# A change to a kernel

A Trainium2 kernel in Tile. Each change is traced through the code before it is run; then its result is given, and at the end why.

## The inputs

From the reference program:

~~~python
kernel_name = 'mk_gnn_ffn_d1_gnn_r8_61dbb5'
~~~

The reference program's inputs, by name, type and shape:

~~~text
x: float32 [1250, 512]
src: int32 [41250]
dst: int32 [41250]
L0_gnn_W1: float32 [128, 512]
L0_gnn_b1: float32 [128]
L0_gnn_W2: float32 [64, 128]
L0_gnn_b2: float32 [64]
L0_gnn_Wd1: float32 [128, 64]
L0_gnn_bd1: float32 [128]
L0_gnn_Wd2: float32 [256, 128]
L0_gnn_bd2: float32 [256]
L0_gnn_Wd3: float32 [512, 256]
L0_gnn_bd3: float32 [512]
L0_ffn_expert_weights: float32 [512, 2]
L0_ffn_expert_indices: int32 [512, 2]
L0_ffn_w1: float32 [8, 512, 256]
L0_ffn_w2: float32 [8, 256, 512]
~~~

## The kernel

This version passes the check below. Parts that the changes do not touch are left out, as marked.

~~~python
from contextlib import ExitStack
import concourse.bass as bass
import concourse.tile as tile
from concourse import mybir
from concourse.masks import make_identity
from concourse._compat import with_exitstack
F32 = mybir.dt.float32
F16 = mybir.dt.float16
BF16 = mybir.dt.bfloat16
U16 = mybir.dt.uint16
I32 = mybir.dt.int32
AF = mybir.ActivationFunctionType
OP = mybir.AluOpType
P = 128
LN_EPS = 1e-5
def kernel_body(tc, *args):
    nc = tc.nc
    with tc.tile_pool(name="flag", bufs=1) as pool:
        flag = pool.tile([1, 1], I32, name="flag")
        sorted_path(tc, flag, *args)
        missed = nc.values_load(flag[0:1, 0:1], min_val=0, max_val=1)
        with tc.If(missed == 1):
            general_path(tc, *args)
GN = 6
SL = 256
WIN = 896
GB = 8
SG = 16
LATE = 2
TW = 16
DBL = 384
# ... lines 32 to 54 left out
):
    nc = tc.nc
    N, D = x.shape
    E = src.shape[0]
    HID = W1T.shape[1]
    LAT = W2T.shape[1]
    D1 = Wd1T.shape[1]
    D2 = Wd2T.shape[1]
    NT = (N + P - 1) // P
    KD = D // P
    K2 = D2 // P
    TOK, TOPK = ew.shape
    TT = TOK // P
    NE, _, FF = w1.shape
    KF = FF // P
    assert HID == P and D1 == P and D == 512 and TOK == 512 and 2 * LAT == P
    NG = (N + GN - 1) // GN
    LASTG = (NG - 1) // SG * SG
    CG = (NG + 1) // 2
    NK = GN * NT
    HT = SL // P
    DS = 21
    NS = CG // DS
    assert HT == 2 and CG <= P and CG % DS == 0 and NT <= TW and GB * NK <= 512
    assert LATE * NT % 4 == 0 and NK % 4 == 0 and DBL % P == 0 and DBL % (SG * GN) == 0
    def rows(t):
        return min(P, N - t * P)
    NF = N // P
    chunks = [(c, min(512, N - c)) for c in range(0, N, 512)]
    WAHEAD = 3
    ctx.enter_context(tc.manual_schedule())
    const = ctx.enter_context(tc.tile_pool(name="const", bufs=1))
    big = ctx.enter_context(tc.tile_pool(name="big", bufs=1))
    wring = ctx.enter_context(tc.tile_pool(name="wring", bufs=WAHEAD))
    work = ctx.enter_context(tc.tile_pool(name="work", bufs=2))
    dram = ctx.enter_context(tc.tile_pool(name="dram", bufs=1, space=bass.MemoryType.DRAM))
    held = ctx.enter_context(tc.tile_pool(name="held", bufs=len(chunks), space=bass.MemoryType.PSUM))
    graph_only = ctx.enter_context(ExitStack())
    graph = graph_only.enter_context(tc.tile_pool(name="graph", bufs=1))
    ohp = graph_only.enter_context(tc.tile_pool(name="ohp", bufs=3))
    accs = graph_only.enter_context(tc.tile_pool(name="accs", bufs=2, space=bass.MemoryType.PSUM))
    mixed = graph_only.enter_context(tc.tile_pool(name="mixed", bufs=3, space=bass.MemoryType.PSUM))
    def held_bank(name):
        return held.tile([P, 512], F32, tag="held", name=name)
    def bank(name):
        return mixed.tile([P, 512], F32, tag="mixed", name=name)
    slope = (GN * E) // N
    half = WIN // 2
    last = E - WIN
    win = graph.tile([CG, 2, WIN], I32)
    rest = []
    for c in range(2):
        starts = [min(max(slope * (c * CG + p) - half, 0), last) for p in range(CG)]
        inner = [p for p in range(CG) if 0 < starts[p] < last]
        lo, hi = inner[0], inner[0] + len(inner) // 16 * 16
        cuts = sorted({0, lo, hi, inner[-1] + 1, CG})
        for a, b in zip(cuts[:-1], cuts[1:]):
            step = starts[a + 1] - starts[a] if b - a > 1 else 0
            assert all(starts[p] == starts[a] + step * (p - a) for p in range(a, b))
            piece = (
                win[a:b, c, :],
                bass.AP(tensor=dst.tensor, offset=dst.offset + starts[a], ap=[[step, b - a], [1, WIN]]),
            )
            if a == lo:
                nc.sync.dma_start(out=piece[0], in_=piece[1])
            else:
                rest.append(piece)
    for to, of in rest:
        nc.scalar.dma_start(out=to, in_=of)
    xs = big.tile([P, NT, D], F32)
    W1s = const.tile([P, KD, HID], F32)
    for t in range(NT):
        nc.sync.dma_start(out=xs[: rows(t), t, :], in_=x[t * P : t * P + rows(t)])
        if t == 0:
            nc.sync.dma_start(out=W1s, in_=W1T.rearrange("(k p) f -> p k f", p=P))
    W2s = const.tile([P, LAT], F32)
    nc.sync.dma_start(out=W2s, in_=W2T)
    Wd1s = const.tile([P, D1], F32)
    for k in range(2):
        nc.sync.dma_start(out=Wd1s[k * LAT : (k + 1) * LAT, :], in_=Wd1T)
    def column(a, n, name):
        t = const.tile([n, 1], F32, name=name)
        nc.sync.dma_start(out=t, in_=a.rearrange("(p o) -> p o", o=1))
        return t
    b1r = const.tile([1, HID], F32)
    nc.sync.dma_start(out=b1r, in_=b1.rearrange("(o f) -> o f", o=1))
    b2s = const.tile([P, 1], F32)
    bd1s = column(bd1, D1, "bd1s")
    bd2s = [column(bd2[k * P : (k + 1) * P], P, f"bd2s{k}") for k in range(K2)]
    gi = const.tile([CG, 2], F32)
    nc.gpsimd.iota(
        gi, pattern=[[CG, 2]], base=0, channel_multiplier=1, allow_small_or_imprecise_dtypes=True
    )
    iota_m = const.tile([P, P], F16)
    nc.gpsimd.iota(
        iota_m, pattern=[[1, P]], base=0, channel_multiplier=0, allow_small_or_imprecise_dtypes=True
    )
    iota_n = const.tile([P, GN, NT], F16)
    nc.gpsimd.iota(
        iota_n,
        pattern=[[TW, GN], [1, NT]],
        base=0,
        channel_multiplier=0,
        allow_small_or_imprecise_dtypes=True,
    )
    iota_n = iota_n.rearrange("p i t -> p (i t)")
    ident = const.tile([P, P], F32)
    make_identity(nc, ident)
    node0 = const.tile([CG, 2], F32)
    nc.vector.tensor_scalar(node0, gi, float(GN), None, op0=OP.mult)
    first = const.tile([CG, 2], F32)
    nc.vector.tensor_scalar(first, gi, float(slope), float(half), op0=OP.mult, op1=OP.subtract)
    nc.vector.tensor_scalar(first, first, 0.0, float(last), op0=OP.max, op1=OP.min)
    lead = const.tile([CG, 2, 2], F32)
    nc.vector.tensor_scalar(lead[:, 0, :], gi, -float(GN), None, op0=OP.mult)
    nc.vector.tensor_scalar(lead[:, 1, :], gi, -float(GN * TW), None, op0=OP.mult)
    ones16 = const.tile([P, 1], F16)
    nc.vector.memset(ones16, 1.0)
    ones = const.tile([P, 1], F32)
    nc.vector.memset(ones, 1.0)
    eps = const.tile([P, 1], F32)
    nc.vector.memset(eps, LN_EPS)
    warm = const.tile([P, 1], F32)
    nc.scalar.activation(warm, eps, AF.Sqrt)
    nc.vector.memset(b2s, 0.0)
    nc.sync.dma_start(out=b2s[:LAT], in_=b2.rearrange("(p o) -> p o", o=1))
    ident16 = const.tile([P, P], F16)
    nc.vector.tensor_copy(ident16, ident)
    identb = const.tile([P, P], BF16)
    nc.vector.tensor_copy(identb, ident)
    mv = const.tile([P, NT, 2], F32)
    dcol = const.tile([P, NT], F32)
    hs = graph.tile([P, NT, HID], F32)
    h2 = graph.tile([P, NT, LAT], F32)
    if NF < NT:
        edge = rows(NF) // 32 * 32
        nc.vector.memset(mv[edge:, NF, :], 1.0)
        nc.vector.memset(dcol[edge:, NF:], 1.0)
        nc.vector.memset(hs[edge:, NF, :], 0.0)
        nc.vector.memset(h2[edge:, NF, :], 0.0)
    lates = [graph.tile([P, SG, NK], F16, name=f"on1_{i}") for i in range(3)]
    for late in lates:
        nc.vector.memset(late, 0.0)
    iota_d = graph.tile([P, 2, HT * CG, GN], F16)
    for c in range(2):
        nc.vector.tensor_copy(
            iota_d[:, c], iota_m[:, :GN].unsqueeze(1).broadcast_to([P, HT * CG, GN])
        )
    nc.vector.memset(iota_d[:, 0, CG:, :LATE], -1.0)
    nc.vector.memset(iota_d[:, 1, CG:LASTG, :LATE], -1.0)
    less = const.tile([CG, 2], F32)
    begin = const.tile([CG, 2], I32)
    sg = graph.tile([CG, 2, SL], I32)
    dg = graph.tile([CG, 2, SL], I32)
    winh = win.bitcast(U16).rearrange("p c (w two) -> p c w two", two=2)
    for c in range(2):
        junk = graph.tile([CG, WIN], F16, tag="junk", name=f"junk{c}")
# ... lines 212 to 228 left out
        for a, to in ((dst, dg), (src, sg)):
# ... lines 230 to 235 left out
    PER = 512 // HID
    products = [held_bank(f"ph{j}") for j in range((NT + PER - 1) // PER)]
    def statistics(t):
        r = rows(t)
        st = work.tile([P, 6], F32, tag="st", name=f"st{t}")
        nc.vector.bn_stats(st[:r], xs[:r, t, :])
        nc.vector.bn_aggr(mv[:r, t, :], st[:r])
    xTs = {}
    def turned(t):
        r = rows(t)
        xc = work.tile([P, D], F32, tag="xc", name=f"xc{t}")
        nc.scalar.activation(xc[:r], xs[:r, t, :], AF.Identity, bias=mv[:r, t, 0:1], scale=-1.0)
        pt = bank(f"pt{t}").rearrange("p (k r) -> p k r", k=KD)
        for k in range(KD):
            nc.tensor.transpose(pt[:, k, :r], xc[:r, k * P : (k + 1) * P], ident[:r, :r])
        xTs[t] = work.tile([P, KD, P], F32, tag="xT", name=f"xT{t}")
        nc.scalar.copy(xTs[t][:, :, :r], pt[:, :, :r])
    def product(t):
        r = rows(t)
        xT = xTs.pop(t)
        to = products[t // PER][:r, (t % PER) * HID : (t % PER + 1) * HID]
        for k in range(KD):
            nc.tensor.matmul(to, xT[:, k, :r], W1s[:, k, :], start=(k == 0), stop=(k == KD - 1))
    keys_m = graph.tile([P, 2 * CG, HT, 4], F16)
    keys_n = graph.tile([P, 2 * CG, HT, 4], F16)
    keys_d = graph.tile([P, 2, HT * CG, 2], F16)
    def keys(c):
        def new(dt, name):
            return graph.tile([CG, SL], dt, tag=name, name=f"{name}{c}")
        key_d = new(F16, "key_d")
        nc.scalar.activation(key_d, dg[:, c, :], AF.Identity, bias=lead[:, 0, c : c + 1])
        scaled = new(F32, "scaled")
        nc.scalar.activation(
            scaled, dg[:, c, :], AF.Identity, bias=lead[:, 1, c : c + 1], scale=float(TW)
        )
        hi7 = new(I32, "hi7")
        nc.vector.tensor_single_scalar(hi7, sg[:, c, :], 7, op=OP.logical_shift_right)
        key_m = new(F16, "key_m")
        nc.vector.scalar_tensor_tensor(
            key_m, hi7, float(-P), sg[:, c, :], op0=OP.mult, op1=OP.add
        )
        key_n = new(F16, "key_n")
        nc.vector.tensor_tensor(key_n, scaled, hi7, op=OP.add)
        return key_m, key_n, key_d
    def turn_keys(c, key_m, key_n, key_d):
        for key, to, name, copy in (
            (key_m, keys_m, "m", nc.scalar.copy),
            (key_n, keys_n, "n", nc.scalar.copy if c else nc.vector.tensor_copy),
            (key_d, keys_d, "d", nc.scalar.copy),
        ):
            pk = bank(f"pk{name}{c}")
            for h in range(HT):
                nc.tensor.matmul(
                    pk[:, h * CG : (h + 1) * CG],
                    key[:, h * P : (h + 1) * P],
                    ident16[:CG, :CG],
                    start=True,
                    stop=True,
                )
            view = pk[:, : HT * CG]
            if name == "d":
                copy(to[:, c], view.unsqueeze(2).broadcast_to([P, HT * CG, 2]))
            else:
                view = view.rearrange("p (h g) -> p g h", h=HT)
                copy(to[:, c * CG : (c + 1) * CG], view.unsqueeze(3).broadcast_to([P, CG, HT, 4]))
    deg = const.tile([DS * GN, 2 * NS], F32)
    dinv = graph.tile([DS * GN, 2 * NS], F32)
    root = graph.tile([DS * GN, 2 * NS], F32)
    lines = dram.tile([2, 2 * CG * GN], F32, name="lines")
    drow = big.tile([P, N], F32)
    rrow = win.rearrange("p c w -> p (c w)").bitcast(F32)[0:1, :N]
    ohd = graph.tile([P, 2, CG * HT, GN], F16)
    def degree_rows(c):
        nc.vector.tensor_tensor(
            ohd[:, c].rearrange("p j (a f) -> p j a f", f=2),
            iota_d[:, c].rearrange("p j (a f) -> p j a f", f=2),
            keys_d[:, c].unsqueeze(2).broadcast_to([P, CG * HT, GN // 2, 2]),
            op=OP.is_equal,
        )
    def degree_sums():
        pd = bank("pd")
        for c in range(2):
            parts = ohd[:, c].rearrange("p (h s g) i -> p s h (g i)", g=DS, h=HT)
            for s in range(NS):
                for h in range(HT):
                    nc.tensor.matmul(
                        pd[: DS * GN, c * NS + s : c * NS + s + 1],
                        parts[:, s, h],
                        ones16,
                        start=(h == 0),
                        stop=(h == HT - 1),
                    )
        nc.scalar.copy(deg, pd[: DS * GN, : 2 * NS])
        nc.scalar.activation(root, deg, AF.Sqrt, bias=ones[: DS * GN])
    def degree_lines():
        nc.vector.reciprocal(dinv, root)
        line = lines[0]
        nc.sync.dma_start(out=line.rearrange("(s q) -> q s", q=DS * GN), in_=dinv)
        nc.sync.dma_start(out=lines[1].rearrange("(s q) -> q s", q=DS * GN), in_=root)
        nc.sync.dma_start(out=dcol[:, :NF], in_=line[: NF * P].rearrange("(t p) -> p t", p=P))
        if NF < NT:
            nc.sync.dma_start(
                out=dcol[: rows(NF), NF : NF + 1], in_=line[NF * P : N].rearrange("(p o) -> p o", o=1)
            )
        nc.sync.dma_start(out=rrow, in_=lines[1:2, :N])
        nc.sync.dma_start(
            out=drow, in_=bass.AP(tensor=line.tensor, offset=line.offset, ap=[[0, P], [1, N]])
        )
    cuts = []
    def cut(h, parts, name):
        r, n = h.shape[0], h.free_size()
        low = work.tile([P, 512], F32, tag="low32", name=f"low{name}")[:r, :n]
        low = low.rearrange("p (a b) -> p a b", b=h.shape[2])
        nc.scalar.copy(parts[0], h)
        def middle():
            nc.vector.tensor_sub(low, h, parts[0])
            nc.scalar.copy(parts[1], low)
        cuts.append(middle)
        cuts.append(lambda: nc.vector.tensor_sub(parts[2], low, parts[1]))
    def cut_on(n):
        for _ in range(min(n, len(cuts))):
            cuts.pop(0)()
    hp = [graph.tile([P, NT, HID], BF16, name=f"hp{i}") for i in range(3)]
    scale = const.tile([P, NT], F32)
    dcol2 = const.tile([P, NT], F32)
    sd = const.tile([P, NT], F32)
    def scales():
        nc.scalar.activation(sd, mv[:, :, 1], AF.Sqrt, bias=eps)
        nc.vector.reciprocal(scale, sd)
        nc.vector.scalar_tensor_tensor(scale, scale, -1.0, dcol, op0=OP.mult, op1=OP.mult)
        nc.vector.tensor_mul(dcol2, dcol, dcol)
    def scaled_parts(j):
        ts = range(j * PER, min(NT, (j + 1) * PER))
        for t in ts:
            r = rows(t)
            nc.scalar.mul(
                hs[:r, t, :],
                products[j][:r, (t - ts[0]) * HID : (t - ts[0] + 1) * HID],
                scale[:r, t : t + 1],
            )
        s = slice(ts[0], ts[-1] + 1)
        cut(hs[:, s, :], [q[:, s, :] for q in hp], f"h{j}")
    T = big.tile([P, NT, NG * GN], BF16)
    supers = [(g, min(SG, NG - g)) for g in range(0, NG, SG)]
    def onehot(to, iota, key):
        n = iota.shape[1]
        j = key.shape[1]
        nc.vector.tensor_tensor(
            to.rearrange("p j (a f) -> p j a f", f=4),
            iota.rearrange("p (a f) -> p a f", f=4).unsqueeze(1).broadcast_to([P, j, n // 4, 4]),
            key.unsqueeze(2).broadcast_to([P, j, n // 4, 4]),
            op=OP.is_equal,
        )
    def source_rows(g0, ng):
        om = ohp.tile([P, SG * HT, P], F16, tag="om", name=f"om{g0}")
        km = keys_m.rearrange("p g h f -> p (g h) f")
        onehot(om[:, : ng * HT], iota_m, km[:, g0 * HT : (g0 + ng) * HT])
        return om
    def target_rows(g0, ng):
        on0 = ohp.tile([P, SG, NK], F16, tag="on0", name=f"on0_{g0}")
        onehot(on0[:, :ng], iota_n, keys_n[:, g0 : g0 + ng, 0, :])
        on1 = lates[g0 // SG % len(lates)]
        n0 = LATE * NT if g0 < LASTG else 0
        onehot(on1[:, :ng, n0:], iota_n[:, n0:], keys_n[:, g0 : g0 + ng, 1, :])
        return on0, on1
    def count(g0, ng, oh, at):
        om, on0, on1 = oh
        acc = accs.tile([P, 512], F32, tag="acc", name=f"acc{g0}")
        for g in range(ng):
            n0 = g * NK
            nc.tensor.matmul(
                acc[:, n0 : n0 + NK], om[:, (at + g) * HT, :], on0[:, at + g, :], start=True, stop=False
            )
            nc.tensor.matmul(
                acc[:, n0 : n0 + NK],
                om[:, (at + g) * HT + 1, :],
                on1[:, at + g, :],
                start=False,
                stop=True,
            )
        nc.scalar.copy(
            T[:, :, g0 * GN : (g0 + ng) * GN],
            acc[:, : ng * NK].rearrange("p (d t) -> p t d", t=NT),
        )
    pieces = []
    def fill(n):
        for _ in range(min(n, len(pieces))):
            pieces.pop(0)()
    h1T = graph.tile([P, N], F32)
    h2hm = big.tile([P, NT, 2 * LAT], BF16)
    h2lo = big.tile([P, NT, LAT], BF16)
    def spread(ps, c, w, t, stationaries, start, stop):
        r = rows(t)
        lo, hi = max(c, t * P), min(c + w, t * P + r)
        whole = [(s, m, T[:r, t, c : c + w], 0, w) for s, m in stationaries]
        loops = []
        if hi > lo:
            loop = identb[:r, lo - t * P : hi - t * P]
            loops = [(s, m, loop, lo - c, hi - c) for s, m in stationaries]
        order = whole + loops if start else loops + whole[::-1]
        for i, (s, m, moving, a, b) in enumerate(order):
            nc.tensor.matmul(
                ps[:m, a:b],
                s[:r, t, :m],
                moving,
                start=start and i == 0,
                stop=stop and i == len(order) - 1,
            )
    def first_layer(c, w, between):
        box = {}
        def part(t):
            if t == 0:
                box["ps"] = bank(f"l1_{c}")
                nc.tensor.matmul(
                    box["ps"][:, :w], b1r, rrow[:, c : c + w], start=True, stop=False
                )
            spread(box["ps"], c, w, t, [(q, HID) for q in hp], False, t == NT - 1)
        def finish():
            nc.scalar.activation(h1T[:, c : c + w], box["ps"][:, :w], AF.Relu)
        def second():
            p2 = bank(f"p2_{c}")
            ts = range(c // P, (c + w + P - 1) // P)
            for t in ts:
                r = rows(t)
                j = (t - ts[0]) * LAT
                nc.tensor.matmul(
                    p2[:r, j : j + LAT], h1T[:, t * P : t * P + r], W2s, start=True, stop=True
                )
                nc.scalar.mul(h2[:r, t, :], p2[:r, j : j + LAT], dcol2[:r, t : t + 1])
            s = slice(ts[0], ts[-1] + 1)
            cut(h2[:, s, :], [h2hm[:, s, :LAT], h2hm[:, s, LAT:], h2lo[:, s, :]], f"g{c}")
        pieces.extend([lambda t=t: part(t) for t in range(NT)])
        pieces.append(finish)
        pieces.extend(between)
        pieces.append(second)
    sums = {}
    def second_parts(c, w, ts):
        def part(t):
            if t == 0:
                sums[c] = held_bank(f"l2_{c}")
            spread(sums[c], c, w, t, [(h2hm, 2 * LAT), (h2lo, LAT)], t == 0, t == NT - 1)
        return [lambda t=t: part(t) for t in ts]
    Wd2s = const.tile([P, D2], F32)
    Wd3s = const.tile([P, K2, D], F32)
    bd3s = const.tile([P, D], F32)
    ews = const.tile([P, TT, TOPK], F32)
    eis = const.tile([P, TT, TOPK], I32)
    expert_w = {}
    def load_expert(e):
        if e < NE:
            a = wring.tile([P, KD, FF], F32, tag="w1", name=f"w1_{e}")
            nc.sync.dma_start(out=a, in_=w1[e].rearrange("(k p) f -> p k f", p=P))
            b = wring.tile([P, KF, D], F32, tag="w2", name=f"w2_{e}")
            nc.sync.dma_start(out=b, in_=w2[e].rearrange("(k p) f -> p k f", p=P))
            expert_w[e] = (a, b)
    for t in range(2):
        statistics(t)
        turned(t)
    made_keys = keys(0)
    statistics(2)
    turn_keys(0, *made_keys)
    for t in range(2):
        product(t)
    made = {0: (source_rows(*supers[0]), *target_rows(*supers[0]))}
    made_keys = keys(1)
    late_keys = made_keys
    nc.sync.dma_start(out=Wd2s, in_=Wd2T)
    nc.sync.dma_start(out=Wd3s, in_=Wd3T.rearrange("(k p) f -> p k f", p=P))
    nc.sync.dma_start(
        out=bd3s, in_=bass.AP(tensor=bd3.tensor, offset=bd3.offset, ap=[[0, P], [1, D]])
    )
    nc.sync.dma_start(out=ews, in_=ew.rearrange("(t p) k -> p t k", p=P))
    nc.sync.dma_start(out=eis, in_=ei.rearrange("(t p) k -> p t k", p=P))
    def weights():
        for e in range(WAHEAD):
            load_expert(e)
    def both(f, *ts):
        return [lambda t=t: f(t) for t in ts]
    plan = {
        (0, 0): both(turned, 2) + [lambda: turn_keys(1, *late_keys)],
        (0, 2): both(statistics, 3),
        (0, 1): both(product, 2),
        (0, 3): both(statistics, 4) + both(degree_rows, 0, 1),
        (1, 0): [degree_sums] + both(turned, 3),
        (1, 2): [degree_lines] + both(statistics, 5),
        (1, 1): both(product, 3) + both(turned, 4),
        (1, 3): both(statistics, 6) + [weights],
        (2, 0): both(product, 4) + both(turned, 5),
        (2, 2): both(statistics, 7),
        (2, 1): both(product, 5) + both(turned, 6),
        (2, 3): both(statistics, 8, 9),
        (3, 0): both(product, 6) + both(turned, 7),
        (3, 2): [scales],
        (3, 1): both(product, 7) + both(turned, 8) + both(scaled_parts, 0),
        (4, 0): both(product, 8) + both(turned, 9) + both(scaled_parts, 1),
        (4, 1): both(product, 9) + both(scaled_parts, 2),
    }
    done = 0
    for k, (g0, ng) in enumerate(supers):
        om, on0, on1 = made.pop(k)
        for at in range(0, SG, GB):
            if k + 1 < len(supers):
                if at == 0:
                    ahead = (source_rows(*supers[k + 1]),)
                else:
                    made[k + 1] = (*ahead, *target_rows(*supers[k + 1]))
            if at < ng:
                count(g0 + at, min(GB, ng - at), (om, on0, on1), at)
            for step in plan.get((k, at // GB), ()):
                step()
            if k > 4:
                fill(3)
            cut_on(2)
            for step in plan.get((k, 2 + at // GB), ()):
                step()
        ready = min(N, (g0 + ng) * GN)
        if ready - done >= DBL and ready < N:
            first_layer(done, ready - done, [])
            done = ready
    begun = done // P
    c0, c1, c2 = chunks
    first_layer(done, N - done, second_parts(*c0, range(begun)))
    pieces.extend(second_parts(*c1, range(begun)))
    while pieces:
        fill(1)
        cut_on(1)
    cut_on(2)
    pieces.extend(second_parts(*c0, range(begun, NT)))
    pieces.extend(second_parts(*c1, range(begun, NT)))
    fill(NT - begun)
    graph_only.close()
    post = ctx.enter_context(tc.tile_pool(name="post", bufs=1))
    psum = ctx.enter_context(tc.tile_pool(name="psum", bufs=5, space=bass.MemoryType.PSUM))
    def bank(name):
        return psum.tile([P, 512], F32, tag="ps", name=name)
    covered = const.tile([DS * GN, 1], F32)
    for t in range(NT):
        r = rows(t)
        nc.vector.tensor_add(xs[:r, t, :], xs[:r, t, :], bd3s[:r])
    z, y1, y2 = {}, {}, {}
    def latent(c, w):
        u = work.tile([P, 512], F32, tag="u", name=f"u2_{c}")
        nc.vector.tensor_mul(u[:, :w], sums[c][:, :w], drow[:, c : c + w])
        z[c] = work.tile([P, 512], F32, tag="z", name=f"z{c}")
        nc.scalar.activation(z[c][:, :w], u[:, :w], AF.Identity, bias=b2s)
    def decode1(c, w):
        p1 = bank(f"pd1_{c}")
        nc.tensor.matmul(p1[:, :w], Wd1s, z[c][:, :w], start=True, stop=True)
        y1[c] = work.tile([P, 512], F32, tag="y1", name=f"y1_{c}")
        nc.scalar.activation(y1[c][:, :w], p1[:, :w], AF.Relu, bias=bd1s)
    def decode2(c, w):
        y2[c] = post.tile([P, K2, 512], F32, tag=f"y2_{c}", name=f"y2_{c}")
        for k in range(K2):
            p2 = bank(f"pd2_{c}_{k}")
            nc.tensor.matmul(
                p2[:, :w], Wd2s[:, k * P : (k + 1) * P], y1[c][:, :w], start=True, stop=True
            )
            nc.scalar.activation(y2[c][:, k, :w], p2[:, :w], AF.Relu, bias=bd2s[k])
    def decode3(c, t):
        r = rows(t)
# ... lines 596 to 607 left out
    x2T = post.tile([P, KD, TOK], F32)
    x2 = post.tile([P, TT, D], F32)
    mv2 = post.tile([P, TT, 2], F32)
    sd2 = post.tile([P, TT], F32)
    rs2 = post.tile([P, TT], F32)
    def second_stats(t):
        st = work.tile([P, 6], F32, tag="st", name=f"st2_{t}")
        nc.vector.bn_stats(st, xs[:, t, :])
        nc.vector.bn_aggr(mv2[:, t, :], st)
    def second_norm():
        nc.scalar.activation(sd2, mv2[:, :, 1], AF.Sqrt, bias=eps)
        nc.vector.reciprocal(rs2, sd2)
        for t in range(TT):
            nc.vector.tensor_scalar(
                x2[:, t, :],
                xs[:, t, :],
                mv2[:, t, 0:1],
                rs2[:, t : t + 1],
                op0=OP.subtract,
                op1=OP.mult,
            )
    def second_turn(t):
        pt = bank(f"qt{t}").rearrange("p (k r) -> p k r", k=KD)
        for k in range(KD):
            nc.tensor.transpose(pt[:, k, :], x2[:, t, k * P : (k + 1) * P], ident)
        nc.scalar.copy(x2T[:, :, t * P : (t + 1) * P], pt)
    eif = const.tile([P, TT * TOPK], F32)
    cw = const.tile([P, NE, TT], F32)
    def router():
        nc.vector.tensor_copy(eif, eis.rearrange("p t k -> p (t k)"))
        for e in range(NE):
            m = work.tile([P, TT, TOPK], F32, tag="cm", name=f"cm{e}")
# ... lines 640 to 648 left out
    def expert(e):
        hT = post.tile([P, KF, TOK], F32, tag=f"hT{e % 2}", name=f"hT{e}")
# ... lines 651 to 690 left out
    second_norm()
    decode1(*c1)
    fill(len(pieces))
    latent(*c2)
    decode2(*c1)
    router()
    decode1(*c2)
    for t in range(TT, 2 * TT):
        decode3(c1[0], t)
    for t in range(TT):
        second_turn(t)
    decode2(*c2)
    for t in range(2 * TT, NT):
        decode3(c2[0], t)
    hT = expert(0)
    for e in range(NE):
        ahead = expert(e + 1) if e + 1 < NE else None
        combine(e, hT)
        load_expert(e + WAHEAD)
        hT = ahead
    pc = bank("pc")
    nc.vector.tensor_reduce(covered, deg, mybir.AxisListType.X, OP.add)
    nc.tensor.matmul(pc[0:1, 0:1], covered, ones[: DS * GN], start=True, stop=True)
    nc.vector.tensor_scalar(flag, pc[0:1, 0:1], float(E), None, op0=OP.not_equal)
@with_exitstack
def general_path(
# ... lines 717 to 721 left out
    W1T: bass.AP,
    b1: bass.AP,
    W2T: bass.AP,
    b2: bass.AP,
    Wd1T: bass.AP,
    bd1: bass.AP,
    Wd2T: bass.AP,
    bd2: bass.AP,
    Wd3T: bass.AP,
    bd3: bass.AP,
# ... lines 732 to 736 left out
):
    nc = tc.nc
    N, D = x.shape
    E = src.shape[0]
    HID = W1T.shape[1]
    LAT = W2T.shape[1]
    D1 = Wd1T.shape[1]
    D2 = Wd2T.shape[1]
    NT = (N + P - 1) // P
    NPAD = NT * P
    KD = D // P
    K2 = D2 // P
    TOK, TOPK = ew.shape
    TT = TOK // P
    NE, _, FF = w1.shape
    KF = FF // P
    assert HID == P and D1 == P and D == 512 and TOK == 512
    def rows(t):
        return min(P, N - t * P)
    chunks = [(c, min(512, N - c)) for c in range(0, N, 512)]
    NB = 3
    WB = (N + NB - 1) // NB
    blocks = [(b * WB, min(WB, N - b * WB)) for b in range(NB)]
    WAHEAD = 3
    const = ctx.enter_context(tc.tile_pool(name="gconst", bufs=1))
    big = ctx.enter_context(tc.tile_pool(name="gbig", bufs=1))
    wring = ctx.enter_context(tc.tile_pool(name="gwring", bufs=WAHEAD))
    ohp = ctx.enter_context(tc.tile_pool(name="gohp", bufs=2))
    work = ctx.enter_context(tc.tile_pool(name="gwork", bufs=2))
    psum = ctx.enter_context(tc.tile_pool(name="gpsum", bufs=8, space=bass.MemoryType.PSUM))
    def bank(name):
        return psum.tile([P, 512], F32, tag="ps", name=name)
    EC = (E + P - 1) // P
# ... lines 770 to 772 left out
    edges_i = const.tile([P, 2, EC], I32)
# ... lines 774 to 786 left out
    iota = const.tile([P, NPAD], F16)
# ... lines 788 to 790 left out
    ident = const.tile([P, P], F32)
    make_identity(nc, ident)
    ones = const.tile([P, P], F32)
    nc.vector.memset(ones, 1.0)
    eps = const.tile([P, 1], F32)
    nc.vector.memset(eps, LN_EPS)
    edges = const.tile([P, 2, EC], F32)
    nc.vector.tensor_copy(edges, edges_i)
    xs = big.tile([P, NT, D], F32)
    NF = N // P
# ... lines 801 to 803 left out
    W1s = const.tile([P, KD, HID], F32)
    nc.scalar.dma_start(out=W1s, in_=W1T.rearrange("(k p) f -> p k f", p=P))
    W2s = const.tile([P, LAT], F32)
    nc.scalar.dma_start(out=W2s, in_=W2T)
    Wd1s = const.tile([LAT, D1], F32)
    nc.scalar.dma_start(out=Wd1s, in_=Wd1T)
    Wd2s = const.tile([P, D2], F32)
    nc.scalar.dma_start(out=Wd2s, in_=Wd2T)
    Wd3s = const.tile([P, K2, D], F32)
    nc.scalar.dma_start(out=Wd3s, in_=Wd3T.rearrange("(k p) f -> p k f", p=P))
    def column(a, n, name):
        t = const.tile([n, 1], F32, name=name)
        nc.scalar.dma_start(out=t, in_=a.rearrange("(p o) -> p o", o=1))
        return t
    b1s = column(b1, HID, "b1s")
    b2s = column(b2, LAT, "b2s")
    bd1s = column(bd1, D1, "bd1s")
    bd2s = [column(bd2[k * P : (k + 1) * P], P, f"bd2s{k}") for k in range(K2)]
    bd3s = const.tile([P, D], F32)
# ... lines 823 to 825 left out
    ews = const.tile([P, TT, TOPK], F32)
    nc.scalar.dma_start(out=ews, in_=ew.rearrange("(t p) k -> p t k", p=P))
    eis = const.tile([P, TT, TOPK], I32)
    nc.scalar.dma_start(out=eis, in_=ei.rearrange("(t p) k -> p t k", p=P))
    expert_w = {}
    def load_expert(e):
        if e < NE:
            a = wring.tile([P, KD, FF], F32, tag="w1", name=f"w1_{e}")
            nc.sync.dma_start(out=a, in_=w1[e].rearrange("(k p) f -> p k f", p=P))
            b = wring.tile([P, KF, D], F32, tag="w2", name=f"w2_{e}")
            nc.sync.dma_start(out=b, in_=w2[e].rearrange("(k p) f -> p k f", p=P))
            expert_w[e] = (a, b)
    for e in range(WAHEAD):
        load_expert(e)
    def normalised(t, r, name):
        st = work.tile([P, 6], F32, tag="st", name=f"{name}st{t}")
        nc.vector.bn_stats(st[:r], xs[:r, t, :])
        mv = work.tile([P, 2], F32, tag="mv", name=f"{name}mv{t}")
        nc.vector.bn_aggr(mv[:r], st[:r])
        sd = work.tile([P, 1], F32, tag="sd", name=f"{name}sd{t}")
        nc.scalar.activation(sd[:r], mv[:r, 1:2], AF.Sqrt, bias=eps[:r])
        rs = work.tile([P, 1], F32, tag="rs", name=f"{name}rs{t}")
        nc.vector.reciprocal(rs[:r], sd[:r])
        xn = work.tile([P, D], F32, tag="xn", name=f"{name}xn{t}")
# ... lines 850 to 853 left out
    def transposed(xn, r, to, name):
        pt = bank(name).rearrange("p (k r) -> p k r", k=KD)
        for k in range(KD):
            nc.tensor.transpose(pt[:, k, :r], xn[:r, k * P : (k + 1) * P], ident[:r, :r])
        nc.scalar.copy(to, pt[:, :, :r])
    hs = big.tile([P, NT, HID], F32)
    def first_product(t):
        r = rows(t)
        xn = normalised(t, r, "a")
        xT = work.tile([P, KD, P], F32, tag="xT", name=f"xT{t}")
        transposed(xn, r, xT[:, :, :r], f"pt{t}")
        ph = bank(f"ph{t}")
        for k in range(KD):
            nc.tensor.matmul(
                ph[:r, :HID], xT[:, k, :r], W1s[:, k, :], start=(k == 0), stop=(k == KD - 1)
            )
        nc.scalar.copy(hs[:r, t, :], ph[:r, :HID])
        nc.gpsimd.tensor_add(xs[:r, t, :], xs[:r, t, :], bd3s[:r])
    for t in range(NT):
        first_product(t)
    T = big.tile([P, NT, N], F32)
    nc.vector.memset(T, 0.0)
    with tc.For_i(0, EC, 1) as j:
        ohs = ohp.tile([P, NPAD], F16, name="ohs")
        nc.vector.tensor_scalar(ohs, iota, edges[:, 0, bass.ds(j, 1)], None, op0=OP.is_equal)
        ohd = ohp.tile([P, NPAD], F16, name="ohd")
# ... lines 880 to 887 left out
    degp = big.tile([P, NPAD], F32)
# ... lines 889 to 897 left out
    def inverse_root(to, ps, name):
        n = to.shape[1]
        sq = work.tile([P, 512], F32, tag="sq", name=name)
        nc.scalar.activation(sq[:, :n], ps[:, :n], AF.Sqrt)
        nc.vector.reciprocal(to, sq[:, :n])
    dcol = const.tile([P, NT], F32)
    pd = bank("pdcol")
# ... lines 905 to 909 left out
    drow = big.tile([P, N], F32)
    for c, w in chunks:
        pr = bank(f"pdrow{c}")
        nc.tensor.matmul(pr[:, :w], ones, degp[:, c : c + w], start=True, stop=True)
        inverse_root(drow[:, c : c + w], pr, f"sqr{c}")
    def spread(h, m, c, w, name):
        ps = bank(name)
        for t in range(NT):
            r = rows(t)
            nc.tensor.matmul(
                ps[:m, :w], h[:r, t, :m], T[:r, t, c : c + w], start=(t == 0), stop=(t == NT - 1)
            )
        u = work.tile([P, 512], F32, tag="u", name=f"u{name}")
        nc.vector.tensor_mul(u[:m, :w], ps[:m, :w], drow[:m, c : c + w])
        return u
# ... lines 925 to 927 left out
    h1T = big.tile([P, N], F32)
    h2 = big.tile([P, NT, LAT], F32)
# ... lines 930 to 941 left out
    eif = const.tile([P, TT * TOPK], F32)
    nc.vector.tensor_copy(eif, eis.rearrange("p t k -> p (t k)"))
    cw = const.tile([P, NE, TT], F32)
    for e in range(NE):
        m = work.tile([P, TT, TOPK], F32, tag="cm", name=f"cm{e}")
# ... lines 947 to 955 left out
    def decode(c, w):
        u = spread(h2, LAT, c, w, f"l2_{c}")
        zT = work.tile([LAT, 512], F32, tag="zT", name=f"zT{c}")
# ... lines 959 to 961 left out
        y1 = work.tile([P, 512], F32, tag="y1", name=f"y1_{c}")
        nc.scalar.activation(y1[:, :w], p1[:, :w], AF.Relu, bias=bd1s)
        y2 = work.tile([P, K2, 512], F32, tag="y2", name=f"y2_{c}")
# ... lines 965 to 984 left out
    x2T = big.tile([P, KD, TOK], F32)
    def second_norm():
        for t in range(TT):
            xn = normalised(t, P, "b")
            transposed(xn, P, x2T[:, :, t * P : (t + 1) * P], f"qt{t}")
    def expert(e):
        hT = work.tile([P, KF, TOK], F32, tag="hT", name=f"hT{e}")
# ... lines 992 to 1029 left out
_TRANSPOSED = {"L0_gnn_W1", "L0_gnn_W2", "L0_gnn_Wd1", "L0_gnn_Wd2", "L0_gnn_Wd3"}
_INS = [
# ... lines 1032 to 1036 left out
def kernel(**inputs):
# ... lines 1038 to 1044 left out
    for name in _INS:
# ... lines 1046 to 1048 left out
        args.append(
            nc.dram_tensor(f"in_{name}_dram", a.shape, _mybir.dt.from_np(a.dtype), kind="ExternalInput").ap()
        )
    shape = _np.shape(inputs["x"])
    args.append(nc.dram_tensor("out_dram", shape, _mybir.dt.float32, kind="ExternalOutput").ap())
# ... lines 1054 to 1058 left out
~~~

## The check

Each version is built for the chip and then run in the instruction-level simulator with its race detector on. The run must end, and the outputs must be finite and agree with the reference within bounds. A version can fail by a data race, a semaphore race, a deadlock, NaN or inf, wrong values, a read of memory that it has not written, or a refusal by the build. The simulator fills memory that was never written with NaN and refuses most reads of bytes that still belong to an earlier tile. Tile gives a tile its slot at its first write; tiles of one tag take their slots in the order in which the code first writes them, while other ready work may be reordered; a deadlock over slots is found when the kernel is built. The race detector takes semaphore waits and drains, with what follows from them, as order. Queue order serves between TensorE's matmuls and transposes, except in the row-tile case below; on another engine it does not order a compute instruction's write after an earlier compute instruction's read, whatever the distance. It also counts as data races, when nothing orders them, two engines on one PSUM bank and 32-partition quadrant, reads included; two matmuls from different row tiles of one tiling mode into one bank and quadrant; and two Pool instructions in which different Q7 cores both read or both write the same 16 partitions, the cores being counted from each operand's start partition. A wait on an engine's compute instruction covers its earlier compute instructions. Most reads of SBUF or PSUM bytes last written under another tensor's name are refused, padding included.

## Change 1, to the kernel above

~~~diff
--- before.py
+++ after.py
@@ -73,9 +73,7 @@
     CG = (NG + 1) // 2
     NK = GN * NT
     HT = SL // P
-    DS = 21
-    NS = CG // DS
-    assert HT == 2 and CG <= P and CG % DS == 0 and NT <= TW and GB * NK <= 512
+    assert HT == 2 and CG <= P and NT <= TW and GB * NK <= 512
     assert LATE * NT % 4 == 0 and NK % 4 == 0 and DBL % P == 0 and DBL % (SG * GN) == 0
     def rows(t):
         return min(P, N - t * P)
@@ -123,24 +121,13 @@
         nc.scalar.dma_start(out=to, in_=of)
     xs = big.tile([P, NT, D], F32)
     W1s = const.tile([P, KD, HID], F32)
-    for t in range(NT):
-        nc.sync.dma_start(out=xs[: rows(t), t, :], in_=x[t * P : t * P + rows(t)])
+    SOON = 5
+    def load_x(t, q):
+        q.dma_start(out=xs[: rows(t), t, :], in_=x[t * P : t * P + rows(t)])
+    for t in range(SOON):
+        load_x(t, nc.sync)
         if t == 0:
             nc.sync.dma_start(out=W1s, in_=W1T.rearrange("(k p) f -> p k f", p=P))
-    W2s = const.tile([P, LAT], F32)
-    nc.sync.dma_start(out=W2s, in_=W2T)
-    Wd1s = const.tile([P, D1], F32)
-    for k in range(2):
-        nc.sync.dma_start(out=Wd1s[k * LAT : (k + 1) * LAT, :], in_=Wd1T)
-    def column(a, n, name):
-        t = const.tile([n, 1], F32, name=name)
-        nc.sync.dma_start(out=t, in_=a.rearrange("(p o) -> p o", o=1))
-        return t
-    b1r = const.tile([1, HID], F32)
-    nc.sync.dma_start(out=b1r, in_=b1.rearrange("(o f) -> o f", o=1))
-    b2s = const.tile([P, 1], F32)
-    bd1s = column(bd1, D1, "bd1s")
-    bd2s = [column(bd2[k * P : (k + 1) * P], P, f"bd2s{k}") for k in range(K2)]
     gi = const.tile([CG, 2], F32)
     nc.gpsimd.iota(
         gi, pattern=[[CG, 2]], base=0, channel_multiplier=1, allow_small_or_imprecise_dtypes=True
@@ -176,13 +163,13 @@
     nc.vector.memset(eps, LN_EPS)
     warm = const.tile([P, 1], F32)
     nc.scalar.activation(warm, eps, AF.Sqrt)
-    nc.vector.memset(b2s, 0.0)
-    nc.sync.dma_start(out=b2s[:LAT], in_=b2.rearrange("(p o) -> p o", o=1))
     ident16 = const.tile([P, P], F16)
     nc.vector.tensor_copy(ident16, ident)
     identb = const.tile([P, P], BF16)
     nc.vector.tensor_copy(identb, ident)
     mv = const.tile([P, NT, 2], F32)
+    deg = const.tile([P, NT], F32)
+    root = const.tile([P, NT], F32)
     dcol = const.tile([P, NT], F32)
     hs = graph.tile([P, NT, HID], F32)
     h2 = graph.tile([P, NT, LAT], F32)
@@ -190,6 +177,8 @@
         edge = rows(NF) // 32 * 32
         nc.vector.memset(mv[edge:, NF, :], 1.0)
         nc.vector.memset(dcol[edge:, NF:], 1.0)
+        nc.vector.memset(root[edge:, NF:], 1.0)
+        nc.vector.memset(deg[edge:, NF:], 0.0)
         nc.vector.memset(hs[edge:, NF, :], 0.0)
         nc.vector.memset(h2[edge:, NF, :], 0.0)
     lates = [graph.tile([P, SG, NK], F16, name=f"on1_{i}") for i in range(3)]
@@ -268,6 +257,9 @@
         nc.scalar.activation(
             scaled, dg[:, c, :], AF.Identity, bias=lead[:, 1, c : c + 1], scale=float(TW)
         )
+        if c == 0:
+            for t in range(SOON, NT):
+                load_x(t, nc.scalar)
         hi7 = new(I32, "hi7")
         nc.vector.tensor_single_scalar(hi7, sg[:, c, :], 7, op=OP.logical_shift_right)
         key_m = new(F16, "key_m")
@@ -298,50 +290,53 @@
             else:
                 view = view.rearrange("p (h g) -> p g h", h=HT)
                 copy(to[:, c * CG : (c + 1) * CG], view.unsqueeze(3).broadcast_to([P, CG, HT, 4]))
-    deg = const.tile([DS * GN, 2 * NS], F32)
-    dinv = graph.tile([DS * GN, 2 * NS], F32)
-    root = graph.tile([DS * GN, 2 * NS], F32)
-    lines = dram.tile([2, 2 * CG * GN], F32, name="lines")
+    line = dram.tile([NT * P], F32, name="line")
     drow = big.tile([P, N], F32)
     rrow = win.rearrange("p c w -> p (c w)").bitcast(F32)[0:1, :N]
-    ohd = graph.tile([P, 2, CG * HT, GN], F16)
+    ohd = graph.tile([P, HT, 2 * CG, GN], F16)
     def degree_rows(c):
         nc.vector.tensor_tensor(
-            ohd[:, c].rearrange("p j (a f) -> p j a f", f=2),
-            iota_d[:, c].rearrange("p j (a f) -> p j a f", f=2),
-            keys_d[:, c].unsqueeze(2).broadcast_to([P, CG * HT, GN // 2, 2]),
+            ohd[:, :, c * CG : (c + 1) * CG].rearrange("p h g (a f) -> p h g a f", f=2),
+            iota_d[:, c].rearrange("p (h g) (a f) -> p h g a f", h=HT, f=2),
+            keys_d[:, c]
+            .rearrange("p (h g) f -> p h g f", h=HT)
+            .unsqueeze(3)
+            .broadcast_to([P, HT, CG, GN // 2, 2]),
             op=OP.is_equal,
         )
+    nodes = ohd.rearrange("p h g i -> p h (g i)")
     def degree_sums():
         pd = bank("pd")
-        for c in range(2):
-            parts = ohd[:, c].rearrange("p (h s g) i -> p s h (g i)", g=DS, h=HT)
-            for s in range(NS):
-                for h in range(HT):
-                    nc.tensor.matmul(
-                        pd[: DS * GN, c * NS + s : c * NS + s + 1],
-                        parts[:, s, h],
-                        ones16,
-                        start=(h == 0),
-                        stop=(h == HT - 1),
-                    )
-        nc.scalar.copy(deg, pd[: DS * GN, : 2 * NS])
-        nc.scalar.activation(root, deg, AF.Sqrt, bias=ones[: DS * GN])
-    def degree_lines():
-        nc.vector.reciprocal(dinv, root)
-        line = lines[0]
-        nc.sync.dma_start(out=line.rearrange("(s q) -> q s", q=DS * GN), in_=dinv)
-        nc.sync.dma_start(out=lines[1].rearrange("(s q) -> q s", q=DS * GN), in_=root)
-        nc.sync.dma_start(out=dcol[:, :NF], in_=line[: NF * P].rearrange("(t p) -> p t", p=P))
-        if NF < NT:
-            nc.sync.dma_start(
-                out=dcol[: rows(NF), NF : NF + 1], in_=line[NF * P : N].rearrange("(p o) -> p o", o=1)
-            )
-        nc.sync.dma_start(out=rrow, in_=lines[1:2, :N])
+        for t in range(NT):
+            r = rows(t)
+            for h in range(HT):
+                nc.tensor.matmul(
+                    pd[:r, t : t + 1],
+                    nodes[:, h, t * P : t * P + r],
+                    ones16,
+                    start=(h == 0),
+                    stop=(h == HT - 1),
+                )
+        for r, ts in ((P, slice(0, NF)), (rows(NT - 1), slice(NF, NT))):
+            nc.scalar.activation(root[:r, ts], pd[:r, ts], AF.Sqrt, bias=ones[:r])
+            nc.scalar.copy(deg[:r, ts], pd[:r, ts])
+    def degree_row():
+        for c, w in chunks:
+            pr = bank(f"pr{c}")
+            for h in range(HT):
+                nc.tensor.matmul(
+                    pr[0:1, :w], ones16, nodes[:, h, c : c + w], start=(h == 0), stop=(h == HT - 1)
+                )
+            nc.scalar.activation(rrow[:, c : c + w], pr[0:1, :w], AF.Sqrt, bias=ones[0:1])
+    def degree_inverse():
+        nc.vector.reciprocal(dcol, root)
+        nc.vector.tensor_mul(dcol2, dcol, dcol)
+        nc.sync.dma_start(out=line.rearrange("(t p) -> p t", p=P), in_=dcol)
         nc.sync.dma_start(
             out=drow, in_=bass.AP(tensor=line.tensor, offset=line.offset, ap=[[0, P], [1, N]])
         )
     cuts = []
+    slot = [0]
     def cut(h, parts, name):
         r, n = h.shape[0], h.free_size()
         low = work.tile([P, 512], F32, tag="low32", name=f"low{name}")[:r, :n]
@@ -350,20 +345,25 @@
         def middle():
             nc.vector.tensor_sub(low, h, parts[0])
             nc.scalar.copy(parts[1], low)
-        cuts.append(middle)
-        cuts.append(lambda: nc.vector.tensor_sub(parts[2], low, parts[1]))
-    def cut_on(n):
-        for _ in range(min(n, len(cuts))):
-            cuts.pop(0)()
+            cuts.append((slot[0], lambda: nc.vector.tensor_sub(parts[2], low, parts[1])))
+        cuts.append((slot[0], middle))
+    def cut_on():
+        ready = [c for c in cuts if c[0] < slot[0]][:2]
+        for c in ready:
+            cuts.remove(c)
+            c[1]()
+        slot[0] += 1
     hp = [graph.tile([P, NT, HID], BF16, name=f"hp{i}") for i in range(3)]
     scale = const.tile([P, NT], F32)
     dcol2 = const.tile([P, NT], F32)
     sd = const.tile([P, NT], F32)
-    def scales():
-        nc.scalar.activation(sd, mv[:, :, 1], AF.Sqrt, bias=eps)
-        nc.vector.reciprocal(scale, sd)
-        nc.vector.scalar_tensor_tensor(scale, scale, -1.0, dcol, op0=OP.mult, op1=OP.mult)
-        nc.vector.tensor_mul(dcol2, dcol, dcol)
+    def deviations(a, b):
+        nc.scalar.activation(sd[:, a:b], mv[:, a:b, 1], AF.Sqrt, bias=eps)
+    def scales(a, b):
+        nc.vector.reciprocal(scale[:, a:b], sd[:, a:b])
+        nc.vector.scalar_tensor_tensor(
+            scale[:, a:b], scale[:, a:b], -1.0, dcol[:, a:b], op0=OP.mult, op1=OP.mult
+        )
     def scaled_parts(j):
         ts = range(j * PER, min(NT, (j + 1) * PER))
         for t in ts:
@@ -441,7 +441,7 @@
                 start=start and i == 0,
                 stop=stop and i == len(order) - 1,
             )
-    def first_layer(c, w, between):
+    def first_layer(c, w):
         box = {}
         def part(t):
             if t == 0:
@@ -461,12 +461,14 @@
                 nc.tensor.matmul(
                     p2[:r, j : j + LAT], h1T[:, t * P : t * P + r], W2s, start=True, stop=True
                 )
+            for t in ts:
+                r = rows(t)
+                j = (t - ts[0]) * LAT
                 nc.scalar.mul(h2[:r, t, :], p2[:r, j : j + LAT], dcol2[:r, t : t + 1])
             s = slice(ts[0], ts[-1] + 1)
             cut(h2[:, s, :], [h2hm[:, s, :LAT], h2hm[:, s, LAT:], h2lo[:, s, :]], f"g{c}")
         pieces.extend([lambda t=t: part(t) for t in range(NT)])
         pieces.append(finish)
-        pieces.extend(between)
         pieces.append(second)
     sums = {}
     def second_parts(c, w, ts):
@@ -488,17 +490,38 @@
             b = wring.tile([P, KF, D], F32, tag="w2", name=f"w2_{e}")
             nc.sync.dma_start(out=b, in_=w2[e].rearrange("(k p) f -> p k f", p=P))
             expert_w[e] = (a, b)
-    for t in range(2):
-        statistics(t)
-        turned(t)
-    made_keys = keys(0)
+    statistics(0)
+    turned(0)
+    statistics(1)
+    turned(1)
+    product(0)
     statistics(2)
-    turn_keys(0, *made_keys)
-    for t in range(2):
-        product(t)
+    turned(2)
+    product(1)
+    first_keys = keys(0)
+    statistics(3)
+    turn_keys(0, *first_keys)
+    turned(3)
+    product(2)
     made = {0: (source_rows(*supers[0]), *target_rows(*supers[0]))}
-    made_keys = keys(1)
-    late_keys = made_keys
+    statistics(4)
+    late_keys = keys(1)
+    W2s = const.tile([P, LAT], F32)
+    nc.sync.dma_start(out=W2s, in_=W2T)
+    Wd1s = const.tile([P, D1], F32)
+    for k in range(2):
+        nc.sync.dma_start(out=Wd1s[k * LAT : (k + 1) * LAT, :], in_=Wd1T)
+    def column(a, n, name):
+        t = const.tile([n, 1], F32, name=name)
+        nc.sync.dma_start(out=t, in_=a.rearrange("(p o) -> p o", o=1))
+        return t
+    b1r = const.tile([1, HID], F32)
+    nc.sync.dma_start(out=b1r, in_=b1.rearrange("(o f) -> o f", o=1))
+    b2s = const.tile([P, 1], F32)
+    nc.vector.memset(b2s, 0.0)
+    nc.sync.dma_start(out=b2s[:LAT], in_=b2.rearrange("(p o) -> p o", o=1))
+    bd1s = column(bd1, D1, "bd1s")
+    bd2s = [column(bd2[k * P : (k + 1) * P], P, f"bd2s{k}") for k in range(K2)]
     nc.sync.dma_start(out=Wd2s, in_=Wd2T)
     nc.sync.dma_start(out=Wd3s, in_=Wd3T.rearrange("(k p) f -> p k f", p=P))
     nc.sync.dma_start(
@@ -511,24 +534,22 @@
             load_expert(e)
     def both(f, *ts):
         return [lambda t=t: f(t) for t in ts]
+    SPLIT = PER * (NT // PER)
     plan = {
-        (0, 0): both(turned, 2) + [lambda: turn_keys(1, *late_keys)],
-        (0, 2): both(statistics, 3),
-        (0, 1): both(product, 2),
-        (0, 3): both(statistics, 4) + both(degree_rows, 0, 1),
-        (1, 0): [degree_sums] + both(turned, 3),
-        (1, 2): [degree_lines] + both(statistics, 5),
-        (1, 1): both(product, 3) + both(turned, 4),
-        (1, 3): both(statistics, 6) + [weights],
-        (2, 0): both(product, 4) + both(turned, 5),
-        (2, 2): both(statistics, 7),
-        (2, 1): both(product, 5) + both(turned, 6),
-        (2, 3): both(statistics, 8, 9),
-        (3, 0): both(product, 6) + both(turned, 7),
-        (3, 2): [scales],
-        (3, 1): both(product, 7) + both(turned, 8) + both(scaled_parts, 0),
-        (4, 0): both(product, 8) + both(turned, 9) + both(scaled_parts, 1),
-        (4, 1): both(product, 9) + both(scaled_parts, 2),
+        (0, 0): both(product, 3) + [lambda: turn_keys(1, *late_keys)],
+        (0, 2): both(statistics, 5),
+        (0, 1): both(turned, 4, 5),
+        (0, 3): both(statistics, 6) + both(degree_rows, 0, 1),
+        (1, 0): both(product, 4) + [degree_sums] + both(turned, 6),
+        (1, 2): [degree_inverse] + both(statistics, 7),
+        (1, 1): both(product, 5) + both(turned, 7) + [lambda: deviations(0, SPLIT)],
+        (1, 3): both(statistics, 8) + [lambda: scales(0, SPLIT), weights],
+        (2, 0): both(product, 6) + both(turned, 8) + both(scaled_parts, 0),
+        (2, 2): both(statistics, 9),
+        (2, 1): both(product, 7) + both(turned, 9) + [lambda: deviations(SPLIT, NT)],
+        (2, 3): [lambda: scales(SPLIT, NT)],
+        (3, 0): both(product, 8) + both(scaled_parts, 1),
+        (3, 1): both(product, 9) + both(scaled_parts, 2) + [degree_row],
     }
     done = 0
     for k, (g0, ng) in enumerate(supers):
@@ -543,23 +564,28 @@
                 count(g0 + at, min(GB, ng - at), (om, on0, on1), at)
             for step in plan.get((k, at // GB), ()):
                 step()
-            if k > 4:
-                fill(3)
-            cut_on(2)
+            cut_on()
+            if k > 3:
+                fill(3 if k < 8 else 4)
             for step in plan.get((k, 2 + at // GB), ()):
                 step()
         ready = min(N, (g0 + ng) * GN)
         if ready - done >= DBL and ready < N:
-            first_layer(done, ready - done, [])
+            first_layer(done, ready - done)
             done = ready
+    c0, c1, c2 = chunks
     begun = done // P
-    c0, c1, c2 = chunks
-    first_layer(done, N - done, second_parts(*c0, range(begun)))
+    fill(len(pieces))
+    first_layer(done, N - done)
+    last = pieces.pop()
+    pieces.extend(second_parts(*c0, range(begun)))
+    pieces.insert(len(pieces) - begun // 2, last)
     pieces.extend(second_parts(*c1, range(begun)))
     while pieces:
         fill(1)
-        cut_on(1)
-    cut_on(2)
+        cut_on()
+    while cuts:
+        cut_on()
     pieces.extend(second_parts(*c0, range(begun, NT)))
     pieces.extend(second_parts(*c1, range(begun, NT)))
     fill(NT - begun)
@@ -568,7 +594,7 @@
     psum = ctx.enter_context(tc.tile_pool(name="psum", bufs=5, space=bass.MemoryType.PSUM))
     def bank(name):
         return psum.tile([P, 512], F32, tag="ps", name=name)
-    covered = const.tile([DS * GN, 1], F32)
+    covered = const.tile([P, 1], F32)
     for t in range(NT):
         r = rows(t)
         nc.vector.tensor_add(xs[:r, t, :], xs[:r, t, :], bd3s[:r])
@@ -710,7 +736,7 @@
         hT = ahead
     pc = bank("pc")
     nc.vector.tensor_reduce(covered, deg, mybir.AxisListType.X, OP.add)
-    nc.tensor.matmul(pc[0:1, 0:1], covered, ones[: DS * GN], start=True, stop=True)
+    nc.tensor.matmul(pc[0:1, 0:1], covered, ones, start=True, stop=True)
     nc.vector.tensor_scalar(flag, pc[0:1, 0:1], float(E), None, op0=OP.not_equal)
 @with_exitstack
 def general_path(
~~~

### Trace

1. Hunks in order.
   - `DS`, `NS` and the `CG % DS` assertion go.
   - x loads: tiles 0..4 stay on sync; tiles 5.. go on the scalar queue inside `keys(0)`.
   - The small weights `W2s`, `Wd1s`, `b1r`, `b2s`, `bd1s`, `bd2s` move down, behind `keys(1)`.
   - `deg` and `root` become const [P, NT], with edge memsets; `dinv` goes.
   - `line` is a DRAM tile [NT*P]; `ohd` is [P, HT, 2*CG, GN]; `degree_rows` gets five-dimensional views.
   - `degree_sums` writes `pd[:r, t]`; `degree_row` makes `rrow` through three `pr` banks; `degree_inverse` makes `dcol`, `dcol2` and `drow`.
   - Cuts carry a slot number; `scales` is split; `second` runs its matmuls first; the prologue, plan, fills and tail are reordered; `covered` is [P, 1].

2. Sizes. The plan runs statistics 0..9, so NT = 10, and there are three chunks. The old assertion `CG % 21 == 0` with NT = 10 gives CG = 105, NG 209 or 210, N in 1249..1260. Take N = 1250: NG = 209, NF = 9, rows(9) = 98, edge 96, and 14 supers. `nodes` has 2*105*6 = 1260 columns, so the slice 1152:1250 and the chunk 1024:1250 lie inside.

3. Does the new `ohd` order number nodes correctly? Flat (g i) is (c*CG+g)*6+i, which is the node number. `pk[:, h*CG + g]` fills `keys_d`, and both `iota_d` and `keys_d` are split "(h g)", which matches. The -1 memsets act on the same h*CG+g index, so the masks still hit the same entries.

4. Is the `is_equal` legal? Shapes are [128, 2, 105, 3, 2], four free dimensions, where the old form had three. The Trainium skill's page on DVE scalar operands names a tensor-tensor layout of three 3-D patterns. Taken per operand, the output's g, a, f are contiguous, giving 2 dimensions; the iota is one run, 1 dimension; the key has h,g joined at step 2, a at step 0 and f at step 1, giving 3. Each pattern therefore fits after adjacent dimensions are joined. Whether the builder joins them is not printed; this stays as the main residual risk.

5. `degree_sums`: for t = 0, `pd[:128, 0:1]` gets h = 0 with start, then h = 1; t = 9 writes `pd[:98, 9:10]`. Each group finishes before the next start, so a cleared bit cannot spoil an open sum; finished data stay. Scalar then reads [:128, 0:9] and [:98, 9:10], exactly the written bytes. `root[96:, 9:]` is memset to 1 and `deg[96:, 9:]` to 0 beforehand, and rows 96..97 are overwritten later under Tile's ordering. The full reads in `reciprocal(dcol, root)` and in `tensor_reduce(covered, deg, ...)` thus meet only written, finite values. `covered` sums real nodes 0..1249, and no target lies above N, so the flag comparison with E keeps its value.

6. `line`: "(t p) -> p t" writes all 1280 elements; `drow` reads the first 1250. The old read also used an `AP` over the line's tensor with an offset, so the dependency goes by the same DRAM tensor, and Tile must put a wait between the two DMAs. `line.tensor` is now taken from the tile itself; other tiles are used directly as access patterns (`win.bitcast`, `iota_n.rearrange`).

7. `rrow`: for chunks 512, 512 and 226, `ones16` is [128, 1], so output is `pr[0:1, :w]`, at most one bank. Scalar writes partition 0 of `win` through the same view used before; 1250 values fit into 2*896. Is it early enough? `degree_row` runs at (3, 1); the first `first_layer` is queued at the end of k = 3 (ready = 384) and filled from k = 4. That closes it.

8. Order of statistics, `turned` and product. Plan order in a super is 0, 2, 1, 3. Statistics 5 (0,2) precedes `turned(5)` (0,1); 6 (0,3) precedes (1,0); 7 (1,2) precedes (1,1); 8 (1,3) precedes (2,0); 9 (2,2) precedes (2,1). The x loads for 5..9 were issued in `keys(0)`, before all of these.
   The `xT` tag has 2 slots: live sets are {0,1}, {1,2}, {2,3}, {3}, {}, {4,5}, {5,6}, {6,7}, {7,8}, {8,9}. Never three.

9. Scales. `degree_inverse` (1,2) gives `dcol`; `deviations(0, 8)` (1,1) follows statistics 0..7; `scales(0, 8)` is at (1,3); `scaled_parts(0)` at (2,0) has products 0..3. `deviations(8, 10)` at (2,1) follows statistics 9; `scales` at (2,3); `scaled_parts(1)` at (3,0) has products up to 7; `scaled_parts(2)` at (3,1) comes after `product(9)`. `mv[96:, 9]` was memset, so the full column is written.

10. Cuts by hand. At (2,0) slot is 4: middle0 is tagged 4 and not run; slot becomes 5. (2,1): middle0 runs, last0 tagged 5. (3,0): middle1 tagged 6, last0 runs. (3,1): middle2 tagged 7, middle1 runs, last1 tagged 7. (4,0): middle2 and last1 run, before `fill(3)`; last2 is tagged 8. (4,1): last2 runs.
   Parts 0..2 at (4,0) need `hp` of j = 0; parts 3..5 at (4,1) need j = 1 at most; parts 8, 9 come in k = 5. All three `hp` parts exist. `low32` has two slots: middle2 opens low2 while low1 lives, and low0 is released. No third tile is waiting.

11. Later pieces: 12 per layer. Layer 0 drains in k = 4, 5 (6 each); layer 384, queued at k = 7, drains at 8 per super in k = 8, 9; layer 768, queued at k = 11, ends at (13,0). Its middle runs at (13,1) and its last in the tail's first `cut_on()`. Tail: 10 parts, finish, 9 parts of c0, with `second` inserted at 20 - 4 = 16. Parts of c0 start after eleven pieces, when `h2lo` for t ≤ 8 is written. The t = 9 cut follows `second`, and `while cuts` empties it before `range(begun, NT)`.

12. Banks. `mixed` has three: `pt`, `pk`, `pd` and `pr` are each evacuated right away; with `l1` open, `p2` and others still find a bank. Held banks pass to `l2` only after `scaled_parts(2)` has read the products. `second` completes matmuls on `p2` before Scalar reads, under Tile waits.

13. Names. `W2s`, `b1r` and `bd1s` are closures assigned before (0,0), so before any call; `dcol2` likewise. `last = pieces.pop()` reuses a name whose printed uses are earlier. `b2s` memset precedes its DMA on the same tile. Left-out lines 212 to 235 and `decode3`, `expert` are not judged. Space barely changes.

14. Weighing: values, order, slots and banks all close. The riskiest new access is the four-free-dimension `is_equal` into `ohd`; its key operand reduces to three dimensions through `.rearrange("p (h g) f -> p h g f", h=HT)`, whose h and g are contiguous. A build refusal there is the main alternative. The forecast is a pass.

Verdict before the run: it passes the check (chance of passing: 74 in 100).

### Result

The version passed the check. It also gave the right result on a Trainium2 chip.

## Why change 1 passed

A near version read memory that it had not written, or went out of bounds:

~~~text
RuntimeError: Attempt to read data for sbuf tensor hp2_192 (id: 46) accessed memory that's uninitialized
~~~

From that version to this one:

~~~diff
--- before.py
+++ after.py
@@ -346,9 +346,11 @@
             nc.vector.tensor_sub(low, h, parts[0])
             nc.scalar.copy(parts[1], low)
+            cuts.append((slot[0], lambda: nc.vector.tensor_sub(parts[2], low, parts[1])))
         cuts.append((slot[0], middle))
-        cuts.append((slot[0] + 1, lambda: nc.vector.tensor_sub(parts[2], low, parts[1])))
     def cut_on():
-        if cuts and cuts[0][0] < slot[0]:
-            cuts.pop(0)[1]()
+        ready = [c for c in cuts if c[0] < slot[0]][:2]
+        for c in ready:
+            cuts.remove(c)
+            c[1]()
         slot[0] += 1
     hp = [graph.tile([P, NT, HID], BF16, name=f"hp{i}") for i in range(3)]
@@ -563,7 +565,7 @@
             for step in plan.get((k, at // GB), ()):
                 step()
+            cut_on()
             if k > 3:
                 fill(3 if k < 8 else 4)
-            cut_on()
             for step in plan.get((k, 2 + at // GB), ()):
                 step()
~~~

The easiest break is the handover from cuts to first-layer matmuls: `part(t)` reads all three `hp` tensors, and `fill` emits those reads on a fixed timetable. The rule, from the code and the check, is that the instruction writing a tile's bytes must be emitted before the one that reads them.

In the passing version `cut_on()` takes up to two cuts already queued in an earlier slot and stands before `fill`. `scaled_parts(2)` queues middle2 in slot 7; middle2 and last1 run at (4,0), last2 at (4,1). Parts 6, 7 and 8 come at (5,0), so `hp[2]` is written for tiles 8 and 9.

The near version popped one cut per slot, after `fill`: middle0 (2,1), last0 (3,0), middle1 (3,1), last1 (4,0), middle2 (4,1), last2 (5,0). At (5,0) `fill(3)` emitted part 8 first, which reads `hp[2][:, 8]` before last2's `tensor_sub(parts[2], low, parts[1])`. The message names `hp2_192` as uninitialized; the reader is likely that part-8 matmul, as `hp[0]` and `hp[1]` were already written there. By this count either hunk alone would put last2 ahead of part 8; not run.

The trace in hindsight. Step 10 decided it: last2 at (4,1), with "parts 8, 9 come in k = 5", is the order the near version lacked. Step 11 is false in two details, neither of which changes the outcome. `fill` stands after `cut_on()`, so the `second` of layer 768, run by `fill` at (13,0), queues its middle with tag 27. At (13,1) the slot is 27 and `c[0] < slot[0]` does not hold, so the middle runs in the tail's first `cut_on()` and the last in its second, still before the parts of c0. The t = 9 cut is emptied inside `while pieces`, two iterations after `second`, so `while cuts` finds nothing to run. Step 14 ranked the `is_equal` layout as the riskiest access and did not name the cut order as such. The result settles that residual doubt from step 4: the build accepted the views. It also settles step 6's DRAM `line` dependency in the simulator, and the chip run gave the right result. Step 2's N = 1250 lies within the derived 1249..1260, and the inputs give it: x is [1250, 512]. Step 13 left lines 212 to 235, `decode3` and `expert` unjudged.

To carry over. When a change re-paces deferred producers against a queue of deferred consumers, count slot by slot the last producer of each tile against the first consumer, including which of the two calls comes first within a slot and how many items each call takes.
